# A change to a kernel

A Trainium2 kernel in raw Bass. Each change is traced through the code before it is run; then its result is given, and at the end why.

## The inputs

From the reference program:

~~~python
kernel_name = 'mk_xattn_ffn_d2_seqx_r4_6bf1f6'
~~~

The reference program's inputs, by name, type and shape:

~~~text
x: float32 [16, 128, 512]
ctx_2048: float32 [16, 128, 512]
L0_xattn_Wi: float32 [1536, 16]
L0_xattn_bi: float32 [16]
L0_xattn_Wf: float32 [1536, 16]
L0_xattn_bf: float32 [16]
L0_xattn_ln_scale: float32 [512]
L0_ffn_rms_weight: float32 [512]
L0_ffn_router_w: float32 [512, 8]
L0_ffn_w_gate: float32 [8, 512, 256]
L0_ffn_w_up: float32 [8, 512, 256]
L0_ffn_w_down: float32 [8, 256, 512]
L0_ffn_sw_gate: float32 [512, 256]
L0_ffn_sw_up: float32 [512, 256]
L0_ffn_sw_down: float32 [256, 512]
L1_xattn_q_w: float32 [512, 2048]
L1_xattn_q_b: float32 [2048]
L1_xattn_k_w: float32 [512, 2048]
L1_xattn_k_b: float32 [2048]
L1_xattn_v_w: float32 [512, 2048]
L1_xattn_v_b: float32 [2048]
L1_xattn_ki_w: float32 [512, 2048]
L1_xattn_ki_b: float32 [2048]
L1_xattn_vi_w: float32 [512, 2048]
L1_xattn_vi_b: float32 [2048]
L1_xattn_o_w: float32 [2048, 512]
L1_xattn_o_b: float32 [512]
L1_xattn_nq_s: float32 [2048]
L1_xattn_nkt_s: float32 [2048]
L1_xattn_nki_s: float32 [2048]
L1_ffn_weight: float32 [512, 512]
L1_ffn_bias: float32 [512]
~~~

## The kernel

This version passes the check below. Parts that the changes do not touch are left out, as marked.

~~~python
from contextlib import ExitStack
import numpy as np
import concourse.bass as bass
from concourse import mybir
F32 = mybir.dt.float32
F32R = mybir.dt.float32r
BF16 = mybir.dt.bfloat16
U32 = mybir.dt.uint32
ALU = mybir.AluOpType
ACT = mybir.ActivationFunctionType
AX = mybir.AxisListType.X
P = 128
B, S, D = 16, 128, 512
T = B * S
C = D // P
GB = 4
G = B // GB
N = GB * S
H0, DH0 = 16, 32
E, F = 8, 256
FC = F // P
TILES = 2 * T // P + E - 1
H1, DH1 = 16, 128
INNER = H1 * DH1
FAR = 1e30
FIRST = 1
DEFERRED = [(2, G - 1), (3, G - 1)]
PARKED = 146016
TAIL = (1, G - 1)
TAIL_W, TAIL_V = 119328, 193568
WO, Q_AHEAD = 129632, 195168
X_LEAD, X_TRAIL = 115232, 59712
TAIL_BANKS = [0, 1, 3, 7]
TAIL_IN_HEADS = 3
LAST_LATE = []
LATE_BANKS = [2, 3, 0, 1]
class Own:
    def __init__(self, eng, sem):
        self.eng, self.sem, self.base, self.done, self.i, self.per = eng, sem, 0, 0, 0, 0
    def enter(self, i, per):
        self.base, self.done, self.i, self.per = self.base + self.done, 0, i, per
    def leave(self, trips):
        assert self.done == self.per, (self.done, self.per)
        self.base, self.done, self.i, self.per = self.base + trips * self.per, 0, 0, 0
    def __call__(self, ins):
        ins.then_inc(self.sem, 1)
# ... lines 47 to 52 stand in the diff
        self.stack.__enter__()
# ... lines 54 to 62 stand in the diff
        self.sems.append(self.nc.alloc_semaphore(name=f"{self.name}_{name}"))
        return self.sems[-1]
    def hold(self, eng, sem):
        eng.sem_inc(sem, 1)
    def block(self):
        return self.stack.enter_context(self.nc.Block())
def within(nc, v, hi):
    return nc.s_assert_within(v, 0, hi, skip_runtime_bounds_check_because="the loop's count bounds it")
def three_passes(nc, out, lead_l, trail_l, lead_r, trail_r, first, last):
    nc.tensor.matmul(out, lead_l, lead_r, start=first, stop=False)
    nc.tensor.matmul(out, lead_l, trail_r, start=False, stop=False)
    return nc.tensor.matmul(out, trail_l, lead_r, start=False, stop=last)
class RowStats:
    def __init__(self, nc, K, ph):
        self.nc, self.K = nc, K
        self.summed, self.aggregated, self.rooted, self.inverted = (
            ph.sem("summed"), ph.sem("aggregated"), ph.sem("rooted"), ph.sem("inverted"))
    def batch(self, b):
        b = bass.ds(b, 1)
        self.nc.vector.bn_stats(self.K.stats[:, b, :].rearrange("p a d -> p (a d)"),
                                self.K.x[:, b, :].rearrange("p a d -> p (a d)")).then_inc(self.summed, 1)
    def deviations(self, dve):
        dve.wait_ge(self.summed, B)
        for b in range(B):
            ins = self.nc.vector.bn_aggr(self.K.mv[:, b, :], self.K.stats[:, b, :])
        ins.then_inc(self.aggregated, 1)
        dve.wait_ge(self.rooted, 1)
        self.nc.vector.reciprocal(self.K.rstd[:], self.K.rstd[:]).then_inc(self.inverted, 1)
        dve.wait_ge(self.inverted, 1)
    def root(self, act):
        act.wait_ge(self.aggregated, 1)
        self.nc.scalar.activation(self.K.rstd[:], self.K.mv[:, :, 1], ACT.Sqrt, bias=self.K.eps5[:, 0:1]
                                  ).then_inc(self.rooted, 1)
def setup(nc, K):
    with Phase(nc, "setup") as ph:
        blank, made = ph.sem("blank"), ph.sem("made")
        block = ph.block()
        @block.gpsimd
        def _(pool):
            nc.gpsimd.memset(K.ident[:], 0.0).then_inc(blank, 1)
            nc.gpsimd.memset(K.eps5[:], 1e-5)
            nc.gpsimd.memset(K.eps6[:], 1e-6)
            nc.gpsimd.memset(K.ones[:], 1.0).then_inc(blank, 1)
# ... lines 106 to 113 left out
def values_and_gates(nc, K, M, A, E1, x_split, lead, trail, a, v_dram, tail_dram, split_dram, xn_dram, ct_dram, g_dram):
    with Phase(nc, "values") as ph:
# ... lines 116 to 156 left out
        cleared, masks = sem("cleared"), sem("masks")
# ... lines 158 to 232 left out
                    if u == GATES[g] + 4:
                        sp.wait_ge(xT_done, (g + 1) * C)
                        sp.dma_start(xn_dram[:, :, g * N:(g + 1) * N].rearrange("c p t -> p c t"), xnT
                                     ).then_inc(xT_stored, 16)
                        if g == G - 1:
                            for c in range(C):
                                sp.dma_start(A.kT[:, c, :], ct_dram[c, :, 0:N]).then_inc(A.kT_ring[c], 16)
                    if u == GATES[g] + 9:
                        sp.wait_ge(m_done, g + 1)
                        sp.dma_start(g_dram[g * H0 * N:(g + 1) * H0 * N].rearrange("(h n) -> h n", n=N), grow[0:H0, :]
                                     ).then_inc(g_stored, 16)
                        if g == 2:
                            sp.wait_ge(wt_done, QUADS * C)
                            sp.wait_ge(g_stored, 16)
                            load_g(2)
                            load_g(3)
                        if g == G - 1:
                            sp.wait_ge(xT_stored, 16 * G)
                            sp.wait_ge(x_product, G * C)
                            for c in range(2):
                                sp.dma_start(A.q[:, c, :], xn_dram[c, :, 0:N]).then_inc(A.q_ring[c], 16)
                            load_g(0)
                            load_g(1)
            store_four(len(FOURS) - 1)
            sp.wait_ge(stored[0], 16 * (len(FOURS) // 2))
            sp.wait_ge(tail_stored, 32)
            sp.wait_ge(split_stored, 2 * G * 16)
            sp.wait_ge(xT_stored, G * 16)
            sp.wait_ge(g_stored, G * 16)
        @block.gpsimd
        def _(pool):
            own = Own(pool, own_pool)
            nc.gpsimd.memset(w_gate[:], 0.0)
            nc.gpsimd.memset(bias[:], 0.0).then_inc(cleared, 1)
            nc.gpsimd.memset(keep[:], 1.0)
            own(nc.gpsimd.memset(pen[:], 0.0))
            nc.gpsimd.memset(keep[:, :, 0:1], 0.0)
            nc.gpsimd.memset(pen[:, :, 0:1], -FAR).then_inc(masks, 1)
            for q in range(1, QUADS):
                pool.wait_ge(raw_loaded, 16 * q)
                if q > 1:
                    pool.wait_ge(product, OPENS[q - 1])
                if q == TAIL[0] + 2:
# ... lines 276 to 281 stand in the diff
            k = u // GB
            if k >= 2 and u % GB < 2:
                eng.wait_ge(stored[(k + TURN) % 2], 16 * (k // 2))
        @block.scalar
        def _(act):
            def turn_lead(t):
                g, c = divmod(t, C)
                act.wait_ge(turned, t + 1)
                nc.scalar.activation(lead[:, c, g * N:(g + 1) * N], ps[:, bank(t), :], ACT.Copy).then_inc(lead_done, 1)
            def turn_plain(t):
                g, c = divmod(t, C)
                if t >= C:
                    act.wait_ge(ct_stored[c], 16 * g)
                act.wait_ge(trail_done, t + 1)
                nc.scalar.activation(plain[:, c, :], ps[:, bank(t), :], ACT.Copy).then_inc(plain_done, 1)
                act.wait_ge(plain_done, t + 1)
                act.dma_start(ct_dram[c, :, g * N:(g + 1) * N], plain[:, c, :]).then_inc(ct_stored[c], 16)
            for t in range(C):
                turn_lead(t)
            for c in range(C):
                act.wait_ge(first_loaded[c], 16)
                nc.scalar.activation(wl[:, 0, c, :], raw[:, c, :], ACT.Copy).then_inc(wl_done, 1)
            for t in range(C):
                turn_plain(t)
            for u in range(UNITS):
                if u + C < G * C:
                    turn_lead(u + C)
                if u % 2 == 0:
                    room(act, u)
                    act.wait_ge(product, u + 1)
                    nc.scalar.activation(slot(u), ps[:, u % 4, :].rearrange("p (h e) -> p h e", h=4), ACT.Copy
                                         ).then_inc(even_done, 1)
                if u + C < G * C:
                    turn_plain(u + C)
                if u == NORMS:
                    act.wait_ge(wsum_done, 1)
                    nc.scalar.activation(w_ctx[:, :, 0, :], w_gate[:, 1], ACT.Copy).then_inc(wc_lead, 1)
                    nc.scalar.activation(w_x[:, :, 0, :], w_gate[:, 0], ACT.Copy).then_inc(wc_lead, 1)
                if u == NORMS + 1:
                    row_stats.root(act)
                for g in range(G):
                    at = u - GATES[g]
                    if 0 <= at < C:
# ... lines 325 to 544 left out
def heads_and_keys(nc, K, M, A, E1, tail_dram, tail_w, tail_v, ctx_dram, ln_scale, xn_dram, ct_dram, g_dram, split_dram, w_dram, b_dram, k_dram, rk):
# ... lines 546 to 551 left out
    with Phase(nc, "heads") as ph:
# ... lines 553 to 713 left out
        def _(pool):
# ... lines 715 to 756 left out
                if b == GB - 1:
                    ins.then_inc(scale_done, 1)
            def add(g, b):
                if b == 0:
                    pool.wait_ge(scale_done, g + 1)
                    ph.hold(pool, held_pool)
                xg = K.x[:, bass.ds(g * GB + b, 1), :].rearrange("p a d -> p (a d)")
                ins = nc.gpsimd.tensor_tensor(xg, xg, piece(sq, b).rearrange("p h e -> p (h e)"), ALU.add)
                if b == GB - 1:
                    ins.then_inc(res_done, 1)
            def body(g, first):
                for n in range(PER):
                    mask(g, n + AHEAD)
                    if 5 <= n < 8:
                        for b in ((0,), (1, 2), (3,))[n - 5]:
                            value(after(g, PER)[0], g + 1, b)
                    if not first:
                        for at, step in ((3, centre), (8, scale), (10, weigh), (12, add)):
                            if at <= n < at + 2:
                                step(g - 1, 2 * (n - at))
                                step(g - 1, 2 * (n - at) + 1)
            for n in range(2):
                mask(0, n)
            for b in range(GB):
                value(0, 0, b)
            for n in range(2, AHEAD):
                mask(0, n)
            nc.gpsimd.memset(total[:], 0.0).then_inc(total_blank, 1)
            pool.wait_ge(loaded_w, 16)
            body(0, True)
            for g in range(1, G):
                body(g, False)
            pool.wait_ge(E1.loaded, 48)
            pool.wait_ge(product, (G - 1) * PER)
            parts = [slice(k * 512, (k + 1) * 512) for k in range(2 * C * F // 512)]
            for k, cols in enumerate(parts):
                nc.gpsimd.tensor_scalar(E1.gate_up[0][:, cols], E1.raw[:, cols], 1.0, None, ALU.mult).then_inc(cut_lead, 1)
                if k:
                    prev = parts[k - 1]
                    pool.wait_ge(cut_lead, k)
                    nc.gpsimd.tensor_tensor(E1.gate_up[1][:, prev], E1.raw[:, prev], E1.gate_up[0][:, prev].bitcast(F32),
                                            ALU.subtract).then_inc(cut_trail, 1)
            pool.wait_ge(cut_lead, len(parts))
# ... lines 800 to 805 stand in the diff
            def exp(g, n, first):
                act.wait_ge(masked, g * PER + n + 1)
                if not (first and n < 2):
                    act.wait_ge(c_done, g * PER + n - 1)
                ph.hold(act, held_act)
                g1, h = after(g, n)
                for b in range(GB):
                    ins = nc.scalar.activation(dec[:, n % 2, b], gmax[:, h // 2 % 4, h % 2 * N + b * S:h % 2 * N + (b + 1) * S],
                                               ACT.Exp, scale=-1.0,
                                               bias=M.nat[:, 0, bass.ds(g1, 1), b, h:h + 1].rearrange("p a h -> p (a h)"))
                ins.then_inc(dec_done, 1)
            def pair(g, k):
                act.wait_ge(pv, g * PER + 2 * k + 2)
                if k == 0 and not (isinstance(g, int) and g == 0):
                    act.wait_ge(norm_done, FIRST + g - 1)
                ph.hold(act, held_act)
                nc.scalar.activation(hraw[:, bass.ds(half(g), 1), :, 2 * k:2 * k + 2, :].rearrange("p a b j e -> p (a b) j e"),
                                     ps[:, k % 2, 0:GB * 2 * (DH0 + 1)].rearrange("p (b j e) -> p b j e", b=GB, j=2),
                                     ACT.Copy).then_inc(h_done, 1)
            def row_sums(g):
                act.wait_ge(h_done, (g + 1) * PAIRS)
                ph.hold(act, held_act)
                nc.scalar.activation(small[:, 0], raw_heads(g)[:, :, DH0], ACT.Abs).then_inc(abs_done, 1)
            def square(g, part):
                if part == 0:
                    act.wait_ge(centred, g + 1)
                    act.wait_ge(res_done, FIRST + g)
                    ph.hold(act, held_act)
                rows = slice(part * 2 * H0, (part + 1) * 2 * H0)
                nc.scalar.activation(sq[:, rows], raw_heads(g)[:, rows, 0:DH0], ACT.Square).then_inc(sq_done, 1)
            def deviation(g):
                act.wait_ge(var_done, g + 1)
                nc.scalar.activation(small[:, 4], small[:, 3], ACT.Sqrt, bias=K.eps6[:, 0:1]).then_inc(std_done, 1)
            def weight_lead(g, m):
                act.wait_ge(raw_loaded[m // 2 % 2], (g * (PER // 4) + m // 4 + 1) * 16)
                if from_unit(g, m, 2):
                    act.wait_ge(product, unit_number(g, m) - 1)
                ph.hold(act, held_act)
                nc.scalar.activation(wl[:, m % 2], raw[:, m // 2 % 2, :, (m % 2) * P:(m % 2 + 1) * P], ACT.Copy
                                     ).then_inc(wl_done, 1)
            def keep_key(g, m):
                u = unit_number(g, m)
                if isinstance(g, int) and u == 0:
# ... lines 849 to 1104 left out
def mlstm(nc, K, E1, x_split, a, tail_dram, tail_w, tail_v, v_dram, split_dram, ct_dram, k_dram, rk):
    xn_dram = nc.dram_tensor("xn_turned", [C, P, T], F32).ap()
    g_dram = nc.dram_tensor("running_max", [H0 * T], F32).ap()
    with Phase(nc, "mlstm") as ph:
# ... lines 1109 to 1118 left out
        with Phase(nc, "of_ctx") as sub:
# ... lines 1120 to 1134 left out
    before = sb("before", [P, P])
# ... lines 1136 to 1242 left out
def turned_and_shared(nc, K, R, E1, tail_w, tail_v, v_dram, lead, trail, normal, logits, rows_dram, gate_up_dram, rk, rk_dram):
# ... lines 1244 to 1246 left out
    with Phase(nc, "shared") as ph:
# ... lines 1248 to 1257 left out
        across = E1.raw[0:2 * E, 0:2 * N].rearrange("p (k n) -> p k n", k=2)
        across_done, upright = sem("across_done"), sem("upright")
        tail_product, tail_kept, tail_stored = sem("tail_product"), sem("tail_kept"), sem("tail_stored")
        zeros = E1.split[:, 1, 1, 0].bitcast(F32)
        zeros_done, blanked = sem("zeros_done"), sem("blanked")
        ms_done, rms_done, own_late = sem("ms_done"), sem("rms_done"), sem("own_late")
        staged, turned, lead_done, trail_done = sem("staged"), sem("turned"), sem("lead_done"), sem("trail_done")
        logit_mm, logit_done = sem("logit_mm"), sem("logit_done")
        down_lead, down_trail, sorted_rows = sem("down_lead"), sem("down_trail"), sem("sorted_rows")
        gu, silu_done, hid_done, hl_done, ht_done = sem("gu"), sem("silu_done"), sem("hid_done"), sem("hl_done"), sem("ht_done")
        down, acc_done, rk_stored = sem("down"), sem("acc_done"), sem("rk_stored")
        block = ph.block()
        ps = K.ps
        def chunks(g):
            return [0, 1, 2, 3] if g < 2 else [1, 2, 3, 0]
        def through(g, c):
            return g * C + chunks(g).index(c) + 1
        def logit_bank(g):
            return ps[:, 4 * (g % 2) + chunks(g)[0], :]
        @block.sync
        def _(sp):
            sp.dma_start(rk_dram.rearrange("(b s) -> s b", s=S), rk[:], allow_slow_non_contiguous=True
                         ).then_inc(rk_stored, 16)
            sp.wait_ge(tail_kept, GB - TAIL_IN_HEADS)
            q, g = TAIL
            sp.dma_start(v_dram[q * 4:q * 4 + 4, :, g * GB:(g + 1) * GB, :].rearrange("h l b e -> l h (b e)"),
                         tail_v[:].rearrange("p h b e -> p h (b e)")).then_inc(tail_stored, 16)
            sp.wait_ge(zeros_done, 1)
            for i in range(2):
                half = (TILES + 1) // 2 * P
                sp.dma_start(rows_dram[i * half:(i + 1) * half, :].rearrange("(n p) d -> p n d", p=P),
                             zeros.unsqueeze(1).broadcast_to([P, half // P, D])).then_inc(blanked, 16)
            sp.wait_ge(upright, G)
            for w_in, where in ((gate_up_dram[0], 0), (gate_up_dram[1], F)):
                sp.dma_start(E1.raw[:, 0:GU].rearrange("p (c f) -> p c f", f=2 * F)[:, :, where:where + F],
                             w_in[0].rearrange("(c p) f -> p c f", p=P)).then_inc(E1.raw_loaded, 16)
            sp.wait_ge(down_trail, 2)
            sp.wait_ge(sorted_rows, 16 * 2 * B)
            for k in range(2):
                sp.dma_start(E1.raw[:, GU + k * D:GU + (k + 1) * D], rows_dram[k * P:(k + 1) * P, :]
                             ).then_inc(E1.h_loaded[k], 16)
            sp.wait_ge(rk_stored, 16)
        @block.gpsimd
# ... lines 1301 to 1306 stand in the diff
            nc.scalar.activation(square[:], square[:], ACT.Sqrt, bias=K.eps6[:, 0:1]).then_inc(rms_done, 1)
            act.wait_ge(E1.small_loaded, 32)
            nc.scalar.activation(rw[:, :, 0, :], E1.rw[:], ACT.Copy).then_inc(rw_lead, 1)
            def turned_rows(g, at):
                for c in chunks(g)[at]:
                    bank = ps[:, 4 * (g % 2) + c, :]
                    act.wait_ge(turned, through(g, c))
                    nc.scalar.activation(lead[:, c, g * N:(g + 1) * N], bank, ACT.Identity, scale=E1.wcol[:, c:c + 1]
                                         ).then_inc(lead_done, 1)
            def keep_across(g):
                act.wait_ge(logit_mm, (g + 1) * C)
                nc.scalar.activation(across[:, g % 2, :], logit_bank(g)[0:2 * E, :], ACT.Copy).then_inc(across_done, 1)
            def keep_logits(g):
                act.wait_ge(tail_stored, 16)
                act.wait_ge(upright, g + 1)
                nc.scalar.activation(logits[:, g * GB:(g + 1) * GB, :],
                                     logit_bank(g)[:, 0:GB * E].rearrange("p (b e) -> p b e", b=GB),
                                     ACT.Identity).then_inc(logit_done, 1)
            first, rest = slice(0, 1), slice(1, C)
            for b in range(TAIL_IN_HEADS, GB):
                act.wait_ge(tail_product, b - TAIL_IN_HEADS + 1)
                nc.scalar.activation(tail_v[:, :, b, :], ps[:, TAIL_BANKS[b], :].rearrange("p (h e) -> p h e", h=4), ACT.Copy
                                     ).then_inc(tail_kept, 1)
            turned_rows(0, slice(0, C))
            turned_rows(1, slice(0, C))
            for g in range(2, G):
                keep_across(g - 2)
                turned_rows(g, first)
                keep_logits(g - 2)
                turned_rows(g, rest)
            keep_across(G - 2)
            keep_across(G - 1)
            keep_logits(G - 2)
            keep_logits(G - 1)
        @block.vector
        def _(dve):
            own = Own(dve, own_late)
            late = slice(EARLY, B)
            own(nc.vector.reciprocal(K.rstd[:, late], K.rstd[:, late]))
            own(nc.vector.tensor_tensor(square[:], K.mv[:, late, 1], K.rstd[:, late], ALU.mult))
            nc.vector.tensor_tensor(square[:], square[:], K.rstd[:, late], ALU.mult).then_inc(ms_done, 1)
            def stage_rows(g):
                if g == G - 1:
                    dve.wait_ge(tail_stored, 16)
                for b in range(g * GB, (g + 1) * GB):
                    ins = nc.vector.tensor_scalar(normal[:, b, :], K.x[:, b, :], K.mv[:, b, 0:1], E1.scale[:, b:b + 1],
                                                  ALU.subtract, ALU.mult)
                ins.then_inc(staged, 1)
            stage_rows(0)
            dve.wait_ge(rms_done, 1)
            own(nc.vector.reciprocal(square[:], square[:]))
            own(nc.vector.tensor_tensor(E1.scale[:, late], K.rstd[:, late], square[:], ALU.mult))
            stage_rows(1)
            nc.vector.tensor_tensor(fold[:], K.ident[0:2 * E, 0:E], K.ident[0:2 * E, E:2 * E], ALU.add).then_inc(fold_done, 1)
            dve.wait_ge(E1.small_loaded, 32)
            dve.wait_ge(rw_lead, 1)
            nc.vector.tensor_tensor(rw[:, :, 1, :], E1.rw[:], rw[:, :, 0, :].bitcast(F32), ALU.subtract).then_inc(rw_trail, 1)
            for g in range(G):
                for c in chunks(g):
                    cols = slice(g * N, (g + 1) * N)
                    dve.wait_ge(lead_done, through(g, c))
                    nc.vector.scalar_tensor_tensor(trail[:, c, cols], ps[:, 4 * (g % 2) + c, :], E1.wcol[:, c:c + 1],
                                                   lead[:, c, cols].bitcast(F32), ALU.mult, ALU.subtract
                                                   ).then_inc(trail_done, 1)
                if g + 2 < G:
                    stage_rows(g + 2)
            dve.wait_ge(logit_done, G)
        def hidden(dve, u, f):
            dve.wait_ge(silu_done, 2 * u + f + 1)
            nc.vector.tensor_tensor(hid[:, f, :], hid[:, f, :], ps[:, 2 * f + 1, :], ALU.mult).then_inc(hid_done, 1)
        counts, placed, slots_done = choose(nc, K, R, ph, block, 7, logits, lambda dve: hidden(dve, 0, 0))
        @block.gpsimd
        def _(pool):
            def scatter(b):
                for j in range(2):
                    nc.gpsimd.indirect_dma_start(
                        out=rows_dram, out_offset=bass.IndirectOffsetOnAxis(ap=R.slot[:, j, b:b + 1], axis=0),
                        in_=normal[:, b, :], in_offset=None).then_inc(sorted_rows, 16)
            pool.wait_ge(slots_done, 1)
            pool.wait_ge(blanked, 32)
            for b in range(B):
                scatter(b)
                if b % 4 == 3:
                    pool.wait_ge(sorted_rows, 16 * 2 * (b + 1))
        @block.scalar
        def _(act):
            for k in range(2):
                cols = slice(k * D, (k + 1) * D)
                act.wait_ge(trail_done, G * C)
                nc.scalar.activation(down_l[:, cols], E1.raw[:, DOWN:][:, cols], ACT.Copy).then_inc(down_lead, 1)
            for u in range(G):
                for f in range(FC):
                    act.wait_ge(gu, 2 * u + f + 1)
                    if u:
                        act.wait_ge(ht_done, 2 * (u - 1) + f + 1)
                    nc.scalar.activation(hid[:, f, :], ps[:, 2 * f, :], ACT.Silu).then_inc(silu_done, 1)
                for f in range(FC):
                    act.wait_ge(hid_done, 2 * u + f + 1)
                    if u >= 2:
                        act.wait_ge(down, 4 * (u - 1))
                    nc.scalar.activation(hl[:, u % 2, f, :], hid[:, f, :], ACT.Copy).then_inc(hl_done, 1)
        @block.vector
        def _(dve):
            def add(u):
                for b in range(GB):
                    dve.wait_ge(down, 4 * u + b + 1)
                    xb = K.x[:, u * GB + b, :]
                    nc.vector.tensor_tensor(xb, xb, ps[:, 4 + b, :], ALU.add).then_inc(acc_done, 1)
            for u in range(G):
                for f in range(FC):
                    if u or f:
                        hidden(dve, u, f)
                for f in range(FC):
                    dve.wait_ge(hl_done, 2 * u + f + 1)
                    nc.vector.tensor_tensor(ht[:, u % 2, f, :], hid[:, f, :], hl[:, u % 2, f, :].bitcast(F32),
                                            ALU.subtract).then_inc(ht_done, 1)
                if u == 0:
                    for k in range(2):
                        cols = slice(k * D, (k + 1) * D)
                        dve.wait_ge(down_lead, k + 1)
                        nc.vector.tensor_tensor(down_t[:, cols], E1.raw[:, DOWN:][:, cols], down_l[:, cols].bitcast(F32),
                                                ALU.subtract).then_inc(down_trail, 1)
                else:
                    add(u - 1)
# ... lines 1431 to 1512 left out
def routed_experts(nc, K, R, E1, rows_dram, hid_dram, y_dram, weights, parked, parked_raw, ct_dram, v_w):
# ... lines 1514 to 1519 left out
    with Phase(nc, "routed") as ph:
# ... lines 1521 to 1631 left out
                store_y((n // 8, n % 8))
            for m in range(Y_DEEP):
                sp.wait_ge(y_stored[m], (TILES - m + Y_DEEP - 1) // Y_DEEP * 16)
        @block.gpsimd
        def _(pool):
            def cut_by_pool(to, src, n):
                cols = [slice(k * 512, (k + 1) * 512) for k in range(src.shape[-1] // 512)]
                for c in cols:
                    nc.gpsimd.tensor_scalar(to[:, 0, c], src[:, c], 1.0, None, ALU.mult).then_inc(own_pool, 1)
                pool.wait_ge(own_pool, n + len(cols))
                for c in cols[:-1]:
                    nc.gpsimd.tensor_tensor(to[:, 1, c], src[:, c], to[:, 0, c].bitcast(F32), ALU.subtract
                                            ).then_inc(own_pool, 1)
                c = cols[-1]
                return n + 2 * len(cols) - 1, nc.gpsimd.tensor_tensor(to[:, 1, c], src[:, c], to[:, 0, c].bitcast(F32),
                                                                       ALU.subtract)
            n = 0
            pool.wait_ge(ready, FIRST_EXPERTS - 1)
            load_gate_up(pool, FIRST_EXPERTS, late_loaded)
            pool.wait_ge(ready, FIRST_EXPERTS)
            load_gate_up(pool, FIRST_EXPERTS + 1, late_loaded)
            for e in range(FIRST_EXPERTS, E):
                pool.wait_ge(late_loaded[e % 2], ((e - FIRST_EXPERTS) // 2 + 1) * 32)
                n, ins = cut_by_pool(w[:, e], raw[e % 2], n)
                ins.then_inc(ready, 1)
                pool.wait_ge(ready, e + 1)
                if e + 2 < E:
                    load_gate_up(pool, e + 2, late_loaded)
            for e in range(4):
                load_down(pool, e)
            for e in range(4):
                if e % 2 == 0:
                    pool.wait_ge(gu, (e // 2 + 1) * (T // P) + 1)
                pool.wait_ge(dn_loaded[e], 16)
                n, ins = cut_by_pool(wd[:, e], raw_dn[e], n)
                ins.then_inc(dn_ready, 1)
                pool.wait_ge(dn_ready, e + 1)
                load_down(pool, e + 4)
            pool.wait_ge(gu, TILES)
            last = slice((G - 1) * N, G * N)
            parts = [[ct_dram[c, :, last] for c in range(C)]]
            parts += [[v_w[c * P:(c + 1) * P, q * N:(q + 1) * N] for c in range(C)] for q, _ in DEFERRED]
            for piece in range(PIECES):
# ... lines 1675 to 1680 stand in the diff
            def cut_piece(c):
                cols = slice(c * 2 * F, (c + 1) * 2 * F)
                nc.scalar.activation(w[:, 0, 0, cols], raw[0][:, cols], ACT.Copy).then_inc(lead_piece, 1)
            def cut_gate_up(e):
                act.wait_ge(raw_loaded[e % 2], (e // 2 + 1) * 32)
                for k in range(2):
                    cols = slice(k * HALF, (k + 1) * HALF)
                    nc.scalar.activation(w[:, e, 0, cols], raw[e % 2][:, cols], ACT.Copy).then_inc(lead_cut, 1)
            def lead_of(t):
                n, par = number(t), t[1] % 2
                act.wait_ge(turned, n + 1)
                if counts(t, 2):
                    act.wait_ge(gu, n - 1)
                ph.hold(act, held_act)
                for c in range(C):
                    ins = nc.scalar.activation(lead[:, par, c, :], ps[:, par, c * P:(c + 1) * P], ACT.Copy,
                                               scale=wcol[:, c:c + 1])
                ins.then_inc(lead_done, 1)
            def silu(t):
                n, par = number(t), t[1] % 2
                act.wait_ge(gu, n + 1)
                if counts(t, 2):
                    act.wait_ge(hid_done, n - 1)
                ph.hold(act, held_act)
                nc.scalar.activation(gated[:, par, :], ps[:, 2 + par, 0:F], ACT.Silu).then_inc(silu_done, 1)
            def keep_hidden(t):
                n, par = number(t), t[1] % 2
                act.wait_ge(hid_turned, n + 1)
                if counts(t, 2):
                    act.wait_ge(hidT_stored[par], pair(t) * 16)
                ph.hold(act, held_act)
                nc.scalar.activation(hidT[:, par], ps[:, 4 + par, 0:F], ACT.Copy).then_inc(hidT_done, 1)
            def store_hidden(t):
                n, par = number(t), t[1] % 2
                act.wait_ge(hidT_done, n + 1)
                ph.hold(act, held_act)
                act.dma_start(hid_dram[bass.ds(n, 1)].rearrange("n p f -> p (n f)"), hidT[:, par]
                              ).then_inc(hidT_stored[par], 16)
            def slot(t):
                if counts(t, 1):
                    lead_of(t)
                if counts(t, 1) and not counts(t, 2):
                    cut_gate_up(2)
# ... lines 1724 to 1924 left out
def queries(nc, K, R, A, L, parked, wo, q_ahead, y_dram, w_dram, b_dram, q_dram, v_dram, rstd, tern_w, tern_dram):
# ... lines 1926 to 1930 left out
    with Phase(nc, "queries") as ph:
# ... lines 1932 to 2023 left out
                    tile, rows_in = A.pieces[(u - 25) // 2]
                    sp.dma_start(tile, rows_in).then_inc(wo_loaded, 16)
                if u == 44:
                    sp.wait_ge(tern_copied, C)
                    sp.dma_start(tern_dram, low.rearrange("p c d -> p (c d)")).then_inc(tern_stored, 16)
                if u == 50:
                    sp.wait_ge(tern_stored, 16)
                    load_ahead(2)
                if u == 54:
                    sp.wait_ge(wt_done, 2 * PAIRS)
                    load_ahead(3)
                    sp.wait_ge(product, LAST[5] + 1)
                    for k in range(HEADS_RING):
                        sp.wait_ge(q_stored[k], 16 * len(range(k, 4, HEADS_RING)))
                    for j in range(4):
                        sp.dma_start(q_ahead[:, j, :], q_dram[j, :, 0:N]).then_inc(q_loaded, 16)
                sp.wait_ge(head_done, u + 1)
                sp.dma_start(q_dram[h, :, g * N:(g + 1) * N], head[:, u % HEADS_RING, :]).then_inc(q_stored[u % HEADS_RING], 16)
            sp.wait_ge(small_loaded, 16 * sum(late == 0 for *_, late in A.loads))
            sp.wait_ge(ahead_loaded, 16 * sum(late > 0 for *_, late in A.loads))
            sp.wait_ge(wo_loaded, 16 * len(A.pieces))
            sp.wait_ge(q_loaded, 16 * 4)
            for k in range(HEADS_RING):
                sp.wait_ge(q_stored[k], 16 * len(range(k, len(UNITS), HEADS_RING)))
        @block.gpsimd
        def _(pool):
            for b in range(B):
                if b >= RING:
                    pool.wait_ge(acc_done, b - RING + 1)
                for j in range(2):
                    nc.gpsimd.indirect_dma_start(
                        out=y[:, b % RING, j, :], out_offset=None, in_=y_dram,
                        in_offset=bass.IndirectOffsetOnAxis(ap=R.slot[:, j, b:b + 1], axis=0)
                    ).then_inc(fetched[b % RING], 16)
            for p in range(EARLY, PAIRS):
                pool.wait_ge(raw_loaded[p % 2], 16 * (p // 2 + 1))
                pool.wait_ge(product, LAST[p - EARLY] + 1)
                for k in range(2):
                    nc.gpsimd.tensor_scalar(wl[:, p % EARLY, 2 * k:2 * k + 2, :], raw[p % 2][:, 2 * k:2 * k + 2, :], 1.0, None,
                                            ALU.mult).then_inc(wl_done, 1)
            pool.wait_ge(staged, G)
            pool.wait_ge(small_loaded, 16 * sum(late == 0 for *_, late in A.loads))
            for b in range(B):
# ... lines 2067 to 2072 stand in the diff
            def weight_lead(p):
                act.wait_ge(raw_loaded[p % 2], 16 * (p // 2 + 1))
                for k in range(2):
                    nc.scalar.activation(wl[:, p, 2 * k:2 * k + 2, :], raw[p % 2][:, 2 * k:2 * k + 2, :], ACT.Copy
                                         ).then_inc(wl_done, 1)
            def root(g):
                act.wait_ge(aggregated, g + 1)
                nc.scalar.activation(K.rstd[:, g * GB:(g + 1) * GB], K.mv[:, g * GB:(g + 1) * GB, 1], ACT.Sqrt,
                                     bias=K.eps5[:, 0:1]).then_inc(rooted, 1)
            def turn_lead(t):
                g, c = divmod(t, C)
                act.wait_ge(turned, t + 1)
                nc.scalar.activation(lead(g, c), ps[:, bank(t), :], ACT.Copy).then_inc(lead_done, 1)
            def keep_late(n):
                i, b = LATE[n]
                if n:
                    act.wait_ge(late_product, n)
                nc.scalar.activation(values[i][:, :, b, :], ps[:, LATE_BANKS[n % 4], :].rearrange("p (h e) -> p h e", h=4), ACT.Copy
                                     ).then_inc(late_kept, 1)
            keep_late(0)
            weight_lead(0)
            weight_lead(1)
            for n in range(1, 5):
                keep_late(n)
            weight_lead(2)
            root(0)
            weight_lead(3)
            for n in range(5, BEFORE_TURN):
                keep_late(n)
            for t in range(C):
                turn_lead(t)
            for n in range(BEFORE_TURN, len(LATE)):
                keep_late(n)
            act.wait_ge(bias_loaded, 16)
            for u, (h, g) in enumerate(UNITS):
                act.wait_ge(product, u + 1)
                if u >= HEADS_RING:
                    act.wait_ge(q_stored[u % HEADS_RING], 16 * (u // HEADS_RING))
                nc.scalar.activation(head[:, u % HEADS_RING, :], ps[:, u % 4, :], ACT.Identity, bias=bias[:, h:h + 1]
                                     ).then_inc(head_done, 1)
                if u >= 2:
                    act.wait_ge(total_done, u - 1)
                nc.scalar.activation(sq[:, u % 2, :], ps[:, u % 4, :], ACT.Square, bias=bias[:, h:h + 1]
# ... lines 2116 to 2305 left out
def attend_and_last(nc, K, A, L, wo, q_ahead, q_dram, k_dram, v_dram, rq, rk_dram, tern_dram, out):
# ... lines 2307 to 2309 left out
    with Phase(nc, "attend") as ph:
# ... lines 2311 to 2694 left out
def two_layers(nc, a, out):
# ... lines 2696 to 2704 left out
    ct_dram = nc.dram_tensor("ctx_turned", [C, P, T], F32).ap()
    parked = nc.alloc_sbuf_tensor_at("parked", [P, 1 + len(DEFERRED), 2, C, N], F32R, offset=PARKED)
    parked_raw = nc.alloc_sbuf_tensor_at("parked_raw", [P, 1 + len(DEFERRED), 2, C, N], F32, offset=PARKED)
    tail_dram = nc.dram_tensor("value_split", [2, C, P, N], F32).ap()
    tail_w = nc.alloc_sbuf_tensor_at("tail_w", [P, 2, C, N], F32R, offset=TAIL_W)
    tail_v = nc.alloc_sbuf_tensor_at("tail_v", [P, 4, GB, DH1], F32, offset=TAIL_V)
    x_split = (nc.alloc_sbuf_tensor_at("x_lead", [P, 2, N], F32R, offset=X_LEAD),
               nc.alloc_sbuf_tensor_at("x_trail", [P, N], F32R, offset=X_TRAIL))
    q_ahead = nc.alloc_sbuf_tensor_at("q_ahead", [P, 4, N], F32, offset=Q_AHEAD)
    wo = nc.alloc_sbuf_tensor_at("wo", [P, H1, 2, D], F32R, offset=WO)
    with ExitStack() as stack:
        kept = lambda name, shape: stack.enter_context(nc.sbuf_tensor(name, shape, F32))
        K = Kept()
        K.x = kept("x_kept", [P, B, D])
        K.ident, K.ones = kept("ident", [P, P]), kept("ones", [P, P])
        K.eps5, K.eps6 = kept("eps5", [P, 1]), kept("eps6", [P, 1])
        K.scrap = kept("scrap", [P, 1])
        rq, rk = kept("rq", [P, B]), kept("rk", [P, B])
        K.ps = stack.enter_context(nc.psum_tensor("banks", [P, 8, 512], F32))
        R = Routing()
        R.weight = kept("weight", [P, 2, B])
        R.slot = stack.enter_context(nc.sbuf_tensor("slot", [P, 2, B], U32))
        R.expert = stack.enter_context(nc.sbuf_tensor("expert", [P, TILES + 1], U32))
        K.stats, K.mv, K.rstd = kept("stats", [P, B, 6]), kept("mv", [P, B, 2]), kept("rstd", [P, B])
        setup(nc, K)
        routed_weights = [a[f"L0_ffn_w_{n}"] for n in ("gate", "up", "down")]
        with Phase(nc, "of_ffn") as outer:
            with Phase(nc, "of_shared") as inner:
                E1 = first_ffn_operands(outer, inner, a)
                mlstm(nc, K, E1, x_split, a, tail_dram, tail_w, tail_v, v_dram, split_dram, ct_dram, k_dram, rk)
                with Phase(nc, "of_x1") as ph:
                    lead, trail = operands(ph)
                    normal, logits = ph.sb("normal", [P, B, D]), ph.sb("logits", [P, B, E])
                    turned_and_shared(nc, K, R, E1, tail_w, tail_v, v_dram, lead, trail, normal, logits, rows_dram, routed_weights, rk, rk_dram)
            routed_experts(nc, K, R, E1, rows_dram, hid_dram, y_dram, routed_weights, parked, parked_raw,
                           ct_dram, a["L1_xattn_vi_w"])
        L = LastWeights()
        L.scale, L.shift = kept("w_scale", [P, 1]), kept("row_shift", [P, (G - 1) * GB])
        L.bias_dram = a["L1_ffn_bias"]
        with Phase(nc, "of_attend") as outer:
            A = attend_weights(outer, a["L1_xattn_o_w"], a["L1_xattn_o_b"], a["L1_xattn_vi_b"],
                               a["L1_xattn_nq_s"], a["L1_xattn_nki_s"], k_dram, v_dram, rk_dram)
            queries(nc, K, R, A, L, parked, wo, q_ahead, y_dram, a["L1_xattn_q_w"], a["L1_xattn_q_b"], q_dram, v_dram, rq,
# ... lines 2748 to 2753 stand in the diff
        'L1_xattn_ki_w', 'L1_xattn_ki_b', 'L1_xattn_vi_w', 'L1_xattn_vi_b', 'L1_xattn_o_w', 'L1_xattn_o_b',
        'L1_xattn_nq_s', 'L1_xattn_nki_s', 'L1_ffn_weight', 'L1_ffn_bias']
def kernel(**inputs):
    import concourse.bacc as bacc
    from concourse.bass_utils import run_bass_kernel_spmd
    nc = bacc.Bacc("TRN2", target_bir_lowering=False, num_devices=1)
    arrays, args = {}, {}
    for name in _INS:
        v = np.ascontiguousarray(inputs[name])
        arrays[f"in_{name}"] = v
        args[name] = nc.dram_tensor(f"in_{name}", v.shape, mybir.dt.from_np(v.dtype), kind="ExternalInput").ap()
    out = nc.dram_tensor("out", (B, S, D), F32, kind="ExternalOutput").ap()
    two_layers(nc, args, out)
    return run_bass_kernel_spmd(nc, [arrays], core_ids=[0]).results[0]["out"]
~~~

## The check

Each version is built for the chip and then run in the instruction-level simulator with its race detector on. The run must end, and the outputs must be finite and agree with the reference within bounds. A version can fail by a data race, a semaphore race, a deadlock, NaN or inf, wrong values, a read of memory that it has not written, or a refusal by the build. The simulator fills memory that was never written with NaN and refuses most reads of bytes that still belong to an earlier tile.

## Change 1, to the kernel above

~~~diff
--- before.py
+++ after.py
@@ -47,6 +47,7 @@
         self.done += 1
         self.eng.wait_ge(self.sem, self.i * self.per + (self.base + self.done))
 class Phase:
+    over = []
     def __init__(self, nc, name):
         self.nc, self.name, self.stack, self.sems = nc, name, ExitStack(), []
     def __enter__(self):
@@ -54,9 +55,13 @@
         return self
     def __exit__(self, *a):
         self.stack.__exit__(*a)
-        if self.sems:
-            self.nc.clear_and_free_semaphores(self.sems)
-            self.nc.all_engine_barrier()
+        Phase.over.append(self.sems)
+    @classmethod
+    def clear_over(cls, nc):
+        for sems in cls.over:
+            if sems:
+                nc.clear_and_free_semaphores(sems)
+        cls.over = []
     def sb(self, name, shape, dt=F32):
         return self.stack.enter_context(self.nc.sbuf_tensor(f"{self.name}_{name}", shape, dt))
     def sem(self, name):
@@ -276,6 +281,7 @@
                     pool.wait_ge(tail_stored, 32)
                 for c in range(C):
                     nc.gpsimd.tensor_scalar(wl[:, q % 2, c, :], raw[:, c, :], 1.0, None, ALU.mult).then_inc(wl_done, 1)
+            Phase.clear_over(nc)
         def slot(u):
             return out[(u // GB + TURN) % 2][:, :, u % GB, :]
         def room(eng, u):
@@ -800,6 +806,7 @@
             nc.gpsimd.tensor_tensor(E1.gate_up[1][:, parts[-1]], E1.raw[:, parts[-1]],
                                     E1.gate_up[0][:, parts[-1]].bitcast(F32), ALU.subtract).then_inc(cut_trail, 1)
             pool.wait_ge(cut_trail, len(parts))
+            Phase.clear_over(nc)
         @block.scalar
         def _(act):
             nc.scalar.activation(K.scrap[:], K.ones[:, 0:1], ACT.Exp)
@@ -1301,6 +1308,7 @@
         def _(pool):
             pool.wait_ge(tail_product, GB - TAIL_IN_HEADS)
             nc.gpsimd.memset(zeros, 0.0).then_inc(zeros_done, 1)
+            Phase.clear_over(nc)
         @block.scalar
         def _(act):
             act.wait_ge(ms_done, 1)
@@ -1675,6 +1683,7 @@
                 k, c = divmod(piece, C)
                 pool.wait_ge(down, 1 + 5 * piece // 2)
                 pool.dma_start(parked_raw[:, k, 1, c], parts[k][c]).then_inc(parked_loaded[piece], 16)
+            Phase.clear_over(nc)
         @block.scalar
         def _(act):
             nc.scalar.activation(K.scrap[:], K.ones[:, 0:1], ACT.Silu)
@@ -2067,6 +2076,7 @@
                 pool.wait_ge(product, BIASED + b)
                 nc.gpsimd.tensor_tensor(K.x[:, b, :], K.x[:, b, :], A.obias[:], ALU.add).then_inc(bias_done, 1)
             pool.wait_ge(bias_done, B)
+            Phase.clear_over(nc)
         @block.scalar
         def _(act):
             nc.scalar.activation(K.scrap[:], K.ones[:, 0:1], ACT.Sqrt)
@@ -2748,6 +2758,8 @@
                     a["L1_ffn_weight"], tern_dram)
             L.normal = A.raw
             attend_and_last(nc, K, A, L, wo, q_ahead, q_dram, k_dram, v_dram, rq, rk_dram, tern_dram, out)
+        Phase.clear_over(nc)
+        nc.all_engine_barrier()
 _INS = ['x', 'ctx_2048', 'L0_xattn_Wi', 'L0_xattn_bi', 'L0_xattn_Wf', 'L0_xattn_bf', 'L0_xattn_ln_scale',
         'L0_ffn_rms_weight', 'L0_ffn_router_w', 'L0_ffn_w_gate', 'L0_ffn_w_up', 'L0_ffn_w_down',
         'L0_ffn_sw_gate', 'L0_ffn_sw_up', 'L0_ffn_sw_down', 'L1_xattn_q_w', 'L1_xattn_q_b',
~~~

### Trace

1. Hunks, in order.
 - `Phase.over = []`: a class list shared by all phases.
 - `__exit__`: no longer clears, and drops `all_engine_barrier()`. It appends `self.sems` to `over`. New `clear_over` calls `nc.clear_and_free_semaphores(sems)` for each stored list, then empties the list.
 - `values`: `Phase.clear_over(nc)` at the end of its Pool program.
 - `heads`: the same, after `pool.wait_ge(cut_trail, len(parts))`.
 - `shared`: the same, at the end of the first of its Pool programs, after the `zeros` memset.
 - `routed`: the same, after the `parked_loaded` DMAs.
 - `queries`: the same, after `pool.wait_ge(bias_done, B)`.
 - `two_layers`: after `attend_and_last`, one more clear and one barrier.
 No buffer, bank, shape or index changes. Only semaphores and barriers do.

2. Does removing the barrier leave the phase boundary open? In the earlier code `self.stack.__exit__(*a)` closes the block, and the clear follows directly. In the passing version no other instruction stands between an engine's last wait of the phase and that clear, so the block's own exit has to bring every engine to the clear. The removed barrier ordered the clear before the next phase's use of the freed numbers. How the exit does its part is left out. On the printed lines the exit still runs, so SBUF reuse across phases, for instance `K.stats` or a freed `ph.sb`, rests on it as before.

3. Are old semaphores safe from a late clear as far as their old users go? Take `setup`: `blank` and `made` reach `over` when its block has closed. `values` clears them at the end of its Pool program, after its last `wl_done` increments for q = 3. Every wait on `blank` and `made` stood before the setup block's exit. No old wait is left to race with this clear.

4. Can a number be handed out twice while still live? `alloc_semaphore` runs while the program is traced. Until `clear_over` is traced the old numbers are still allocated, so the next phase's `sem(...)` calls at its top take different numbers. Peak demand is about two phases together, against the 256 on the core, of which some are reserved. The total cannot be formed, since most `sem` lines are left out. In `shared` alone about 35 names are printed, so two such phases stay below the limit.

5. What about `E1.*` and `A.*` semaphores, which outlive an inner phase? `E1.loaded`, `E1.raw_loaded` and `E1.h_loaded` come from `first_ffn_operands(outer, inner, a)`, that is from phases `of_ffn` and `of_shared`. Those lists reach `over` only when those phases exit. `of_shared` exits before `routed_experts`, whose Pool program clears it at the end. `routed_experts` still receives `E1`; if it used a semaphore from `inner` it would already have used a cleared one in the earlier code. Nothing new there.

6. `values`, more closely: the clear is traced in the middle of the block, before `@block.scalar`. From that line on the freed numbers can be allocated again inside the same block. Does the printed rest call `sem`? `cleared, masks = sem(...)` stands near the top. The printed scalar program only uses names already bound. `setup` frees two names there. Lines 325 to 544 are left out, so a later `sem` call there is unknown.

7. `heads`: the printed Act functions after the clear use `dec_done`, `h_done`, `abs_done` and others as bound names. No `sem(` is printed after the clear. The lists cleared are those of `values` and any phase closed with it.

8. `shared`: the order of tracing is decisive. The top creates its names. Then `@block.sync`, then the first `@block.gpsimd` containing
 `pool.wait_ge(tail_product, GB - TAIL_IN_HEADS)`, the memset with `zeros_done`, and `Phase.clear_over(nc)`.
 After Act and DVE programs, the same block continues with
 `counts, placed, slots_done = choose(nc, K, R, ph, block, 7, logits, ...)`.
 `slots_done` is a semaphore: the second Pool program does `pool.wait_ge(slots_done, 1)`. It is not among the names created at the top in the printed lines; it is returned by a call that takes `ph`. So semaphores are allocated after the clear of the `heads` names has been traced, and those numbers are on the free list by then.

9. Does anything order the run-time clear against the new users? The clear runs in the Pool program after the memset, with 4 - 3 = 1 as the value awaited on `tail_product`. Its preceding signal is `zeros_done`, incremented by the memset, so SP's `sp.wait_ge(zeros_done, 1)` learns of the memset but not of the clear after it. On the printed lines DVE and Act take their order from `ms_done`, `rms_done`, `turned`, `logit_done` and so on: none comes from Pool after the clear. DVE's last printed act before `choose` is `dve.wait_ge(logit_done, G)`, whose chain runs through Act, PE and `tail_stored` from SP. `tail_stored` is issued before SP's `zeros_done` wait. No printed link leads from the clear to an increment made by `choose`.

10. Is the wait itself ordered? `pool.wait_ge(slots_done, 1)` follows the clear on the same Pool queue, so that wait stands after it. For the increments from DVE, and waits between DVE, PE and Act inside `choose`, the printed lines show no such order. By the skill's account engines are independent and synchronise only through semaphores, so a time gap of many microseconds gives no order. An increment and a clear of one number would then be unordered.

11. What could close it? Two things are unseen: whether the allocator hands the freed numbers out again at once or first uses untouched ones, and whether `choose` puts Pool work before its increments that other engines await. In the earlier code the trailing barrier closed this for every phase; here the clear sits inside a block that still allocates.

12. `routed` and `queries`: no `sem(` call is printed after their clears. In `routed` the clear takes the `shared` names, `of_x1` and `of_shared`. After `pool.wait_ge(gu, TILES)` and the piece loop, Pool stands late. The parked DMAs increment `parked_loaded`, a name of the live phase, so the clear does not touch it.

13. The last hunk: `attend` names, `queries` names and the outer phase's names. `A`'s phase `of_attend` closes before the final `Phase.clear_over(nc)`, so all are cleared, then the barrier follows. `over` is emptied, so a second build starts clean.

14. Weighing: no data access changes its order on the printed lines, so values, NaN and bounds look untouched. Deadlock would need a clear to wipe a live count, which is the same fault as step 9 at its worst. The place most likely to be met is `shared`: numbers freed in its first Pool program and allocated again by `choose`, with no printed edge from the clear to the other engines. The forecast is a semaphore race, held back by the unseen allocator order and the unseen body of `choose`; failing that, it passes.

Verdict before the run: it fails with a semaphore race (chance of passing: 45 in 100).

### Result

The version failed with a semaphore race.

~~~text
SemaphoreRace: DVE (I-6801) increments semaphore 107:shared_choose_own from 0 to 1 but is not ordered after Pool (I-6659), which cleared it: on hardware the increment may land before that and be discarded.
~~~

## Trying a fix

Steps 8 to 10 found this: Pool's I-6659 is the clear in the first Pool program of `shared`; DVE's I-6801 raises 107, reallocated as `shared_choose_own`, from 0 to 1. The repair must free the numbers only after `choose` has allocated, so the clear goes into the second Pool program.

~~~diff
--- before.py
+++ after.py
@@ -1309,5 +1309,4 @@
             pool.wait_ge(tail_product, GB - TAIL_IN_HEADS)
             nc.gpsimd.memset(zeros, 0.0).then_inc(zeros_done, 1)
-            Phase.clear_over(nc)
         @block.scalar
         def _(act):
@@ -1397,4 +1396,5 @@
                 if b % 4 == 3:
                     pool.wait_ge(sorted_rows, 16 * 2 * (b + 1))
+            Phase.clear_over(nc)
         @block.scalar
         def _(act):
~~~

`choose` now takes numbers that the `heads` list does not hold, and the freed ones first serve a later phase, behind the block's exit. The new cost is a higher peak of live semaphores while `choose` allocates, likely below the limit. A `sem` call in lines 1431 to 1512, or after the clear in another phase's left-out lines, could still race. A pass is the likelier outcome. Chance of passing: 82 in 100.

The patched version passed the check.

The run confirms that nothing else in the check fails once this clear is traced after `choose`; the patched version was not run on a chip. It cures the fault, adds no wait, and gives up only the early freeing. "must free the numbers only after `choose` has allocated" is false: a signal from the clear to the incrementing engines would also serve. The remark on lines 1431 to 1512 guessed at left-out code, and "the freed ones first serve a later phase, behind the block's exit" rests on the same lines and on an exit whose code is not printed.

## Why change 1 failed

The rule is the message's: a new increment must be ordered after the clear of its semaphore. The Trainium skill agrees that engines meet only through semaphores. In the original kernel `self.nc.all_engine_barrier()` followed each clear before its numbers were used again.

A chip is exposed too: by the message the increment may be discarded, and a wait counting on it could then hang; a stale count could likewise let a wait through early (not run).

The trace in hindsight. The forecast was right and reached the real cause. Steps 8 to 10 decided it. The result settles step 11's doubts: the allocator did hand a freed number to `choose`, and nothing orders this DVE increment after the clear.

Step 4 is false in "about 35 names are printed": the printed `sem(` lines of `shared` create 27.

Step 2 is false as worded in "no other instruction stands between an engine's last wait of the phase and that clear": in `values` Pool's `tensor_scalar` calls follow its last printed wait, and in `routed` a `dma_start` does; its conclusion, that the block's exit must bring the engines to the clear, does not depend on this.

Steps 3 (`QUADS`), 4, 5 (`first_ffn_operands`), 6 and 11 rest on left-out lines. The other four phase-end clears stand unchanged in the patched version.

To carry over. When semaphore clears move from a barrier into one engine's program, check for semaphores allocated later in the trace, first of all in the same block: a reused number needs an order from the clear to every new increment of it.
